# Gate logits of the MoE stage rebuilt as four column-tiled partial products, a ScalarE copy and a summing product

A Trainium2 kernel in raw Bass, reviewed for correctness before it was run.

## The reference

~~~python
import numpy as np
import jax
import jax.numpy as jnp
def _softmax(x, axis=-1):
    return jax.nn.softmax(x, axis=axis)
def _gelu(x):
    return jax.nn.gelu(x, approximate=True)
def _silu(x):
    return jax.nn.silu(x)
def _sigmoid(x):
    return jax.nn.sigmoid(x)
def _layernorm(x, axis=-1, eps=1e-05):
    m = jnp.mean(x, axis=axis, keepdims=True)
    v = jnp.var(x, axis=axis, keepdims=True)
    return (x - m) / jnp.sqrt(v + eps)
def _scatter_add(tgt, idx, src, axis=0):
    return tgt.at[idx].add(src)
def _segment_sum(src, seg, n):
    return jax.ops.segment_sum(src, seg, n)
kernel_name = 'mk_adj_ffn_d1_adj_r2_1af256'
def setup_inputs(seed: int=0):
    np.random.seed(seed)
    _w = jnp.asarray
    def _rec_inputs():
        import jax
        import jax.numpy as jnp
        _gk = jax.random.key(seed)
        x = -0.000929 + 1 * jax.random.normal(jax.random.fold_in(_gk, 1), (8192, 128), jnp.float32)
        _w = (1.0 + jnp.arange(8192, dtype=jnp.float32)) ** (-0.5)
        _w = _w / _w.mean()
        _pij = jnp.clip(0.00195312 * _w[:, None] * _w[None, :], 0.0, 1.0)
        _a = jax.random.uniform(jax.random.fold_in(_gk, 2), (8192, 8192)) < _pij
        _a = jnp.logical_or(_a, jnp.eye(8192, dtype=bool))
        _af = _a.astype(jnp.float32)
        _af = _af / jnp.maximum(_af.sum(-1, keepdims=True), 1.0)
        adj = _af
        return (x, adj)
    x, adj = _rec_inputs()
    def _L0_gnn_setup():
        import jax, jax.numpy as jnp
        import numpy as np
        from jax import lax
        D_MODEL = 128
        D_STATE = 16
        D_CONV = 4
        EXPAND = 2
        D_INNER = EXPAND * D_MODEL
        DT_RANK = (D_MODEL + 15) // 16
        N = 2048
        EPS = 1e-05
        def _mamba(h, w_in, conv_w, conv_b, w_xp, w_dt, b_dt, A_log, D_skip, w_out):
            L = h.shape[0]
            xz = h @ w_in
            xc, z = (xz[:, :D_INNER], xz[:, D_INNER:])
            xpad = jnp.pad(xc, ((D_CONV - 1, 0), (0, 0)))
            xconv = sum((xpad[k:k + L] * conv_w[:, k] for k in range(D_CONV))) + conv_b
            u = jax.nn.silu(xconv)
            dbc = u @ w_xp
            dt = jax.nn.softplus(dbc[:, :DT_RANK] @ w_dt + b_dt)
            B = dbc[:, DT_RANK:DT_RANK + D_STATE]
            C = dbc[:, DT_RANK + D_STATE:]
            A = -jnp.exp(A_log)
            dA = jnp.exp(dt[:, :, None] * A[None])
            dBu = dt[:, :, None] * B[:, None, :] * u[:, :, None]
            def step(hst, inp):
                dAt, dBut, Ct = inp
                hst = dAt * hst + dBut
                return (hst, hst @ Ct)
            _, ys = lax.scan(step, jnp.zeros((D_INNER, D_STATE), h.dtype), (dA, dBu, C))
            y = ys + u * D_skip
            y = y * jax.nn.silu(z)
            return y @ w_out
        key = jax.random.key(seed)
        ks = jax.random.split(key, 16)
        x = jax.random.normal(ks[0], (N, D_MODEL), dtype=jnp.float32)
        a = jax.random.uniform(ks[1], (N, N), dtype=jnp.float32)
        adj = a / a.sum(axis=1, keepdims=True)
        s = lambda fi, fo: 1.0 / np.sqrt(fi)
        gcn_w = jax.random.uniform(ks[2], (D_MODEL, D_MODEL), jnp.float32, -s(D_MODEL, 0), s(D_MODEL, 0))
        gcn_b = jnp.zeros((D_MODEL,), jnp.float32)
        ln_g = jnp.ones((D_MODEL,), jnp.float32)
        ln_b = jnp.zeros((D_MODEL,), jnp.float32)
        w_in = jax.random.normal(ks[3], (D_MODEL, 2 * D_INNER), jnp.float32) * s(D_MODEL, 0)
        conv_w = jax.random.normal(ks[4], (D_INNER, D_CONV), jnp.float32) * s(D_CONV, 0)
        conv_b = jnp.zeros((D_INNER,), jnp.float32)
        w_xp = jax.random.normal(ks[5], (D_INNER, DT_RANK + 2 * D_STATE), jnp.float32) * s(D_INNER, 0)
        w_dt = jax.random.normal(ks[6], (DT_RANK, D_INNER), jnp.float32) * s(DT_RANK, 0)
        b_dt = jnp.log(jnp.expm1(jnp.exp(jax.random.uniform(ks[7], (D_INNER,), jnp.float32, np.log(0.001), np.log(0.1)))))
        A_log = jnp.log(jnp.broadcast_to(jnp.arange(1, D_STATE + 1, dtype=jnp.float32), (D_INNER, D_STATE)))
        D_skip = jnp.ones((D_INNER,), jnp.float32)
        w_out = jax.random.normal(ks[8], (D_INNER, D_MODEL), jnp.float32) * s(D_INNER, 0)
        return dict(x=x, adj=adj, gcn_w=gcn_w, gcn_b=gcn_b, ln_g=ln_g, ln_b=ln_b, w_in=w_in, conv_w=conv_w, conv_b=conv_b, w_xp=w_xp, w_dt=w_dt, b_dt=b_dt, A_log=A_log, D_skip=D_skip, w_out=w_out)
    _L0_gnn_all = _L0_gnn_setup()
    _L0_gnn_in = {k: v for k, v in _L0_gnn_all.items() if k in ('gcn_w', 'gcn_b', 'ln_g', 'ln_b', 'w_in', 'conv_w', 'conv_b', 'w_xp', 'w_dt', 'b_dt', 'A_log', 'D_skip', 'w_out')}
    del _L0_gnn_all
    def _L0_ffn_setup():
        import jax, jax.numpy as jnp
        import numpy as np
        C = 128
        HID = 512
        E = 8
        TEMP = 1.0
        key = jax.random.key(seed)
        ks = jax.random.split(key, 7)
        x = jax.random.normal(ks[0], (8, 8192, C), dtype=jnp.float32)
        W1 = jax.random.normal(ks[1], (C, HID), dtype=jnp.float32) * 0.02
        b1 = jnp.zeros((HID,), dtype=jnp.float32)
        Wg = jax.random.normal(ks[2], (HID, E), dtype=jnp.float32) * 0.02
        bg = jnp.zeros((E,), dtype=jnp.float32)
        Wd = jax.random.normal(ks[3], (E, HID, C), dtype=jnp.float32) * 0.02
        bd = jnp.zeros((E, C), dtype=jnp.float32)
        return {'x': x, 'W1': W1, 'b1': b1, 'Wg': Wg, 'bg': bg, 'Wd': Wd, 'bd': bd}
    _L0_ffn_all = _L0_ffn_setup()
    _L0_ffn_in = {k: v for k, v in _L0_ffn_all.items() if k in ('W1', 'b1', 'Wg', 'bg', 'Wd', 'bd')}
    del _L0_ffn_all
    return {'x': x, 'adj': adj, 'L0_gnn_gcn_w': _L0_gnn_in['gcn_w'], 'L0_gnn_gcn_b': _L0_gnn_in['gcn_b'], 'L0_gnn_ln_g': _L0_gnn_in['ln_g'], 'L0_gnn_ln_b': _L0_gnn_in['ln_b'], 'L0_gnn_w_in': _L0_gnn_in['w_in'], 'L0_gnn_conv_w': _L0_gnn_in['conv_w'], 'L0_gnn_conv_b': _L0_gnn_in['conv_b'], 'L0_gnn_w_xp': _L0_gnn_in['w_xp'], 'L0_gnn_w_dt': _L0_gnn_in['w_dt'], 'L0_gnn_b_dt': _L0_gnn_in['b_dt'], 'L0_gnn_A_log': _L0_gnn_in['A_log'], 'L0_gnn_D_skip': _L0_gnn_in['D_skip'], 'L0_gnn_w_out': _L0_gnn_in['w_out'], 'L0_ffn_W1': _L0_ffn_in['W1'], 'L0_ffn_b1': _L0_ffn_in['b1'], 'L0_ffn_Wg': _L0_ffn_in['Wg'], 'L0_ffn_bg': _L0_ffn_in['bg'], 'L0_ffn_Wd': _L0_ffn_in['Wd'], 'L0_ffn_bd': _L0_ffn_in['bd']}
def reference(x, adj, L0_gnn_gcn_w, L0_gnn_gcn_b, L0_gnn_ln_g, L0_gnn_ln_b, L0_gnn_w_in, L0_gnn_conv_w, L0_gnn_conv_b, L0_gnn_w_xp, L0_gnn_w_dt, L0_gnn_b_dt, L0_gnn_A_log, L0_gnn_D_skip, L0_gnn_w_out, L0_ffn_W1, L0_ffn_b1, L0_ffn_Wg, L0_ffn_bg, L0_ffn_Wd, L0_ffn_bd):
    import jax
    import jax.numpy as jnp
    def _L0_gnn_ref(x, adj, gcn_w, gcn_b, ln_g, ln_b, w_in, conv_w, conv_b, w_xp, w_dt, b_dt, A_log, D_skip, w_out):
        import jax, jax.numpy as jnp
        import numpy as np
        from jax import lax
        D_MODEL = 128
        D_STATE = 16
        D_CONV = 4
        EXPAND = 2
        D_INNER = EXPAND * D_MODEL
        DT_RANK = (D_MODEL + 15) // 16
        N = 2048
        EPS = 1e-05
        def _mamba(h, w_in, conv_w, conv_b, w_xp, w_dt, b_dt, A_log, D_skip, w_out):
            L = h.shape[0]
            xz = h @ w_in
            xc, z = (xz[:, :D_INNER], xz[:, D_INNER:])
            xpad = jnp.pad(xc, ((D_CONV - 1, 0), (0, 0)))
            xconv = sum((xpad[k:k + L] * conv_w[:, k] for k in range(D_CONV))) + conv_b
            u = jax.nn.silu(xconv)
            dbc = u @ w_xp
            dt = jax.nn.softplus(dbc[:, :DT_RANK] @ w_dt + b_dt)
            B = dbc[:, DT_RANK:DT_RANK + D_STATE]
            C = dbc[:, DT_RANK + D_STATE:]
            A = -jnp.exp(A_log)
            dA = jnp.exp(dt[:, :, None] * A[None])
            dBu = dt[:, :, None] * B[:, None, :] * u[:, :, None]
            def step(hst, inp):
                dAt, dBut, Ct = inp
                hst = dAt * hst + dBut
                return (hst, hst @ Ct)
            _, ys = lax.scan(step, jnp.zeros((D_INNER, D_STATE), h.dtype), (dA, dBu, C))
            y = ys + u * D_skip
            y = y * jax.nn.silu(z)
            return y @ w_out
        h = jax.nn.relu(adj @ x @ gcn_w + gcn_b)
        mu = h.mean(-1, keepdims=True)
        var = h.var(-1, keepdims=True)
        h = (h - mu) * lax.rsqrt(var + EPS) * ln_g + ln_b
        return _mamba(h, w_in, conv_w, conv_b, w_xp, w_dt, b_dt, A_log, D_skip, w_out)
    def _L0_ffn_ref(x, W1, b1, Wg, bg, Wd, bd):
        import jax, jax.numpy as jnp
        import numpy as np
        C = 128
        HID = 512
        E = 8
        TEMP = 1.0
        orig_shape = x.shape
        xf = x.reshape(-1, orig_shape[-1])
        H = jax.nn.gelu(xf @ W1 + b1, approximate=False)
        probs = jax.nn.softmax((H @ Wg + bg) / TEMP, axis=-1)
        assign = jnp.argmax(probs, axis=-1)
        out = jnp.zeros_like(xf)
        for e in range(Wd.shape[0]):
            y = H @ Wd[e] + bd[e]
            sel = (assign == e)[:, None]
            out = out + jnp.where(sel, probs[:, e:e + 1] * y, 0.0)
        return out.reshape(orig_shape)
    x = x + _L0_gnn_ref(_layernorm(x, axis=-1), adj, L0_gnn_gcn_w, L0_gnn_gcn_b, L0_gnn_ln_g, L0_gnn_ln_b, L0_gnn_w_in, L0_gnn_conv_w, L0_gnn_conv_b, L0_gnn_w_xp, L0_gnn_w_dt, L0_gnn_b_dt, L0_gnn_A_log, L0_gnn_D_skip, L0_gnn_w_out)
    x = x + _L0_ffn_ref(_layernorm(x, axis=-1)[None], L0_ffn_W1, L0_ffn_b1, L0_ffn_Wg, L0_ffn_bg, L0_ffn_Wd, L0_ffn_bd)[0]
    return x
_drawn_inputs = setup_inputs
def setup_inputs(seed=0):
    import zlib
    import numpy as np
    out = dict(_drawn_inputs(seed))
    spreads = {'L0_gnn_gcn_b': (0.0, 0.1),
     'L0_gnn_ln_g': (1.0, 0.2),
     'L0_gnn_ln_b': (0.0, 0.1),
     'L0_gnn_conv_b': (0.0, 0.1),
     'L0_gnn_D_skip': (1.0, 0.2),
     'L0_ffn_b1': (0.0, 0.8),
     'L0_ffn_bg': (0.0, 0.461),
     'L0_ffn_bd': (0.0, 0.626)}
    factors = {'L0_ffn_W1': 5.371, 'L0_ffn_Wg': 5.303, 'L0_ffn_Wd': 7.124}
    for name, (base, spread) in spreads.items():
        noise = np.random.default_rng([zlib.crc32(name.encode()), seed]).standard_normal(out[name].shape)
        drawn = base * np.exp(spread * noise) if base else spread * noise
        out[name] = jnp.asarray(drawn.astype(out[name].dtype))
    for name, factor in factors.items():
        out[name] = (out[name] * factor).astype(out[name].dtype)
    return out
~~~

## The kernel before

This version passed the check below.

Parts that the change does not touch are left out, as marked.

~~~python
from contextlib import ExitStack
import concourse.bass as bass
from concourse import mybir
P = 128
T = 512
SLOTS = 16
GROUP = 2
RING = 4
BC_RING = 4
EPS = 1e-5
TAPS = 4
EXPERTS = 8
PICKS = 4
FLUSH = 5
REC = 2 * P + 2
OUT_SLOTS = (0, 10, 11, 12)
EVEN = (2,) * SLOTS
SHARE = (3, 3, 2, 3, 2, 2, 2, 1, 2, 2, 0, 3, 2, 3, 0, 2)
MAIN = {-2: EVEN, -1: (0, 1, 1, 0, 0, 1, 0, 0, 5, 1, 0, 1, 1, 1, 1, 0),
        0: (0, 0, 0, 0, 0, 0, 1, 2, 2, 2, 3, 2, 2, 3, 3, 3),
        1: (0, 0, 0, 2, 2, 2, 2, 2, 2, 2, 2, 2, 2, 2, 2, 2),
        2: (0, 0, 2, 2, 2, 2, 2, 2, 2, 2, 2, 2, 2, 2, 2, 2),
        3: (0, 3, 2, 2, 2, 2, 2, 2, 2, 2, 2, 2, 2, 2, 2, 3)}
LEAD = {0: (4, 3, 3, 3, 3, 3), 1: (4, 3, 2), 2: (3, 3), 3: (4,)}
FRONT = {0: (6, 6, 7, 7, 8, 8, 9, 10, 11, 12, 12, 13, 14, 15, 15, 15),
# ... lines 26 to 28 left out
ALU = mybir.AluOpType
ACT = mybir.ActivationFunctionType
# ... lines 31 to 34 left out
AX = mybir.AxisListType.X
EXP_LN_SET = "natural_log_exp_and_others"
COLS = {}
# ... lines 38 to 42 left out
NCOLS = _at
def gnn_mamba_moe(nc, x_rows, x_cols, adj, vecs, consts, sel, gcn_w, w_in, w_xp, w_dt, w_out, W1, Wg, Wd, bd, out):
    J = x_rows.shape[1]
    N = x_cols.shape[1]
    TILES = N // T
    GROUPS = J // GROUP
    BLOCKS = T // P
    BATCHES = TILES - 4
    SPACE = EXPERTS * 2048
    AREAS, PARTS = 4, 8
    assert TILES % 2 == 0 and TILES >= 6 and GROUPS % RING == 0 and GROUP * GROUPS == J
    with ExitStack() as ctx:
        def sb(name, shape, dt=F32):
            return ctx.enter_context(nc.sbuf_tensor(name, shape, dt))
        def bank(name, n=1):
            return ctx.enter_context(nc.psum_tensor(name, [P, n, T], F32))
        vec_sb = sb("vec_sb", [P, NCOLS])
        const_sb = sb("const_sb", [P, 3, P])
        ident, center, mean = const_sb[:, 0, :], const_sb[:, 1, :], const_sb[:, 2, :]
        gcn_sb = sb("gcn_sb", [P, P])
        win_sb = sb("win_sb", [P, 4, P])
        w1_sb = sb("w1_sb", [P, 4, P])
        wxp_sb = sb("wxp_sb", [P, 2, P])
        wdt_sb = sb("wdt_sb", [40, 2, P])
        wout_sb = sb("wout_sb", [P, 2, P])
        wg_sb = sb("wg_sb", [P, 4, EXPERTS])
        negA = sb("negA", [P, 2, SLOTS])
        xz_bias = sb("xz_bias", [P, 4])
        eps_col = sb("eps_col", [P, 1])
        nodes = sb("nodes", [P, J, P])
        ring = sb("ring", [P, RING, GROUP, T])
        front_a = sb("front_a", [P, T])
        front_b = sb("front_b", [P, T])
        conv_in = sb("conv_in", [P, 2, TAPS - 1 + T])
        z_sb = sb("z_sb", [P, 2, 2, T])
        u_sb = sb("u_sb", [P, 2, T])
        soft = sb("soft", [P, 2, T])
        dt_sb = sb("dt_sb", [P, 2, 2, T])
# ... lines 81 to 84 left out
        bc_dram = nc.dram_tensor("bc_dram", (2, SLOTS, 2, T), F32)
# ... lines 86 to 93 left out
        H = sb("H", [P, 4, T])
# ... lines 95 to 103 left out
        bins = nc.dram_tensor("bins", (SPACE + 1, REC), F32)
        wd_rows = nc.dram_tensor("wd_rows", (EXPERTS, P, 4 * P + P // 2), F32)
# ... lines 106 to 180 left out
            return ap.rearrange("p b c -> p (b c)")
        def over_blocks(ap):
            return ap.unsqueeze(1).broadcast_to([P, BLOCKS, EXPERTS])
        PER = {}
        def sem(name, per=1):
            s = ctx.enter_context(nc.semaphore(name))
            PER[name] = per
            return s
        weights_in = sem("weights_in")
        node_in = [sem(f"node_in{n}") for n in range(8)]
        ring_in = [sem(f"ring_in{r}") for r in range(RING)]
        adj_used = sem("adj_used", GROUPS)
        table_in, last_in, part_step, part_in = sem("table_in"), sem("last_in"), sem("part_step"), sem("part_in")
        zero_in = [sem(f"zero_in{n}") for n in range(AREAS)]
        start_v, start_a, start_p, start_c = sem("start_v"), sem("start_a"), sem("start_p"), sem("start_c")
        node_sum, node_cen, node_sq, node_var, node_ready = (
            sem("node_sum"), sem("node_cen"), sem("node_sq"), sem("node_var"), sem("node_ready"))
        node_ln, node_rstd = sem("node_ln"), sem("node_rstd")
        agg_ready, gcn_done, gcn_ready = sem("agg_ready"), sem("gcn_done"), sem("gcn_ready")
        cen_done, sq_ready, var_done = sem("cen_done"), sem("sq_ready"), sem("var_done")
        ln_ready, rstd_ready, hn_ready = sem("ln_ready"), sem("rstd_ready"), sem("hn_ready")
        xz_done, xz_ready, tail_ready = sem("xz_done", 4), sem("xz_ready", 4), sem("tail_ready")
        conv_first, conv_step = sem("conv_first", 2), sem("conv_step", 2 * (TAPS - 1))
        u_ready, dbc_done = sem("u_ready"), sem("dbc_done")
        rows_ready, low_ready, rows_out = sem("rows_ready"), sem("low_ready"), sem("rows_out", 16)
# ... lines 206 to 254 left out
                    at = first + sum(counts[:s])
                    found += [(tile, g) for g in range(at, at + (counts[s] if s < len(counts) else 0))]
                tile += 1
            return found
        def next_state(s, mamba, front):
            if s + 1 < SLOTS:
                return ((0, s + 1),) if mamba else ()
            return ((1, 0),) if front else ()
        block = ctx.enter_context(nc.Block())
        @block.sync
        def _(sp):
            def small_weights():
                for dst, src in ((vec_sb[:], vecs), (const_sb[:], consts), (gcn_sb[:], gcn_w), (win_sb[:], w_in),
                                 (wxp_sb[:], w_xp), (wdt_sb[:], w_dt[0:40]), (wout_sb[:], w_out), (w1_sb[:], W1), (wg_sb[:], Wg),
                                 (H[0:EXPERTS, 0, 0:P], bd[0:EXPERTS, 0])):
                    sp.dma_start(dst, src).then_inc(weights_in, 16)
            def expert_row(e):
                sp.dma_start(wd_rows.ap()[e, :, 0:4 * P].rearrange("p (k c) -> p k c", k=4), Wd[:, :, e]
                             ).then_inc(table_in, 16)
                sp.dma_start(wd_rows.ap()[e, :, 4 * P:], bd[e:e + 1, 0, 0:P // 2].broadcast_to([P, P // 2])
                             ).then_inc(table_in, 16)
                if e == 0:
                    sp.wait_ge(start_c, 10)
                    sp.dma_start(bins.ap()[SPACE:], got[0:1, 0, 0]).then_inc(last_in, 16)
            def clear_bins(n):
                area, part = n // PARTS, n % PARTS
# ... lines 281 to 285 left out
            def load_experts(dst, slot, done):
                for j in range(PICKS):
                    e = sp.value_load(owner[0:1, slot, j:j + 1], min_val=0, max_val=EXPERTS - 1)
                    sp.dma_start(dst[:, j], wd_rows.ap()[bass.ds(e, 1)].rearrange("a p n -> p (a n)")
                                 ).then_inc(done, 16)
            def body(i, p, adjacency, front, mamba, ffn, scatter, batch, late):
                c = Count(sp, i)
                q = 1 - p
                if i == TILES - 2:
                    sp.wait_ge(adj_used, GROUPS * TILES)
                    sp.dma_start(wd_dense, Wd).then_inc(dense_in, 16)
                    sp.dma_start(bd_cells, bd[0:BLOCKS * EXPERTS].rearrange("p b c -> p (b c)")).then_inc(dense_in, 16)
                for s in range(SLOTS):
                    for tile, g in groups_at(i, s):
# ... lines 300 to 312 left out
                    if s == 0 and i == 4:
                        sp.wait_ge(table_in, 16 * 2 * EXPERTS)
                        sp.wait_ge(part_step, 6)
                        sp.dma_start(wd_rows.ap()[:, 0:3, 4 * P:],
                                     bd_parts[:].bitcast(F32)).then_inc(part_in, 16)
                    if s == 7 and batch:
                        sp.wait_ge(part_in, 16)
                        c.wait(by_done, -6, PICKS)
                        c.wait(ctrl_step, -4, 13)
# ... lines 322 to 329 left out
            for f in range(FLUSH):
                k = BATCHES + f
                if f != 2:
                    Count(sp, k).wait(by_done, -2 if f < 2 else -3, PICKS)
                sp.wait_ge(flush_step, 20 * f + 20)
                load_experts(experts_of(f), 2 + f, wd_late_in[f])
            sp.wait_ge(sum_step, 1 + 9 * BLOCKS)
            sp.dma_start(out[(TILES - 1) * T:, :].rearrange("(b p) c -> p b c", p=P), sums).then_inc(last_out, 16)
            for r in range(2):
                sp.wait_ge(out_in[r], 16 * PICKS * ((BATCHES + FLUSH + 1 - r) // 2))
            sp.wait_ge(last_out, 16)
        @block.gpsimd
        def _(pool):
# ... lines 343 to 436 left out
        def _(act):
# ... lines 438 to 449 left out
                if e:
                    act.wait_ge(node_var, e)
                    rstd = row_rstd[:, (e - 1) * part:e * part]
                    nc.scalar.activation(rstd, rstd, ACT.Ln, bias=eps_col[:, 0:1], scale=1.0 / P).then_inc(node_ln, 1)
                    act.wait_ge(node_ln, e)
                    nc.scalar.activation(rstd, rstd, ACT.Exp, scale=-0.5).then_inc(node_rstd, 1)
            act.wait_ge(weights_in, 16 * 10)
            nc.scalar.activation(negA[:].rearrange("p a b -> p (a b)"), vec("A_log", 0, 32), ACT.Exp
                                 ).then_inc(start_a, 1)
            act.wait_ge(start_p, 1)
            nc.scalar.copy(xz_bias[:], ps_y[:, 0, 0:4]).then_inc(start_a, 1)
            act.wait_ge(start_a, 2)
            def body(i, p, adjacency, front, mamba, ffn, scatter, batch, late):
                c = Count(act, i)
                q = 1 - p
                fast = ffn and not front
                f = FRONT.get(i, range(SLOTS))
                def keep_state(s):
                    for d, t, live in ((0, s - 1, mamba), (-1, SLOTS - 1, ffn)):
                        if live and (t >= 0 if d == 0 else s == 0):
                            c.wait(scan_ready, d, t + 1)
                            nc.scalar.copy(state[:, :, t:t + 1], hidden[:, t % 2, :, T - 1:T]).then_inc(state_ready, 1)
                def exp_decay(s):
                    for d, t in next_state(s, mamba, front):
                        c.wait(dt_ready, d, 1)
# ... lines 475 to 484 left out
                            c.wait(hc_ready, d, t - BC_RING + 1)
                            act.dma_start(bc_ring[:, t % BC_RING],
                                          bc_dram.ap()[p if d == 0 else q, t:t + 1].broadcast_to([P, 2, T])
                                          ).then_inc(bc_in[t % BC_RING], 16)
                for s in range(SLOTS):
                    keep_state(s)
                    if front and s == f[0]:
                        c.wait(adj_used, 1, GROUPS)
                        c.wait(xz_done, 1, 0)
                        nc.scalar.copy(front_a[:], ps_adj[:, 0]).then_inc(agg_ready, 1)
                    if front and s == f[1]:
                        c.wait(gcn_done, 1, 1)
                        nc.scalar.activation(front_b[:], ps_f[:, 0], ACT.Relu, bias=vec("gcn_b")
                                             ).then_inc(gcn_ready, 1)
                    if front and s == f[2]:
                        c.wait(cen_done, 1, 1)
                        nc.scalar.activation(front_a[:], ps_f[:, 0], ACT.Square).then_inc(sq_ready, 1)
                    if front and s == f[3]:
                        c.wait(var_done, 1, 1)
                        nc.scalar.activation(front_b[:], ps_f[:, 1], ACT.Ln, bias=eps_col[:, 0:1]).then_inc(ln_ready, 1)
                        c.wait(ln_ready, 1, 1)
                        nc.scalar.activation(front_b[:], front_b[:], ACT.Exp, scale=-0.5).then_inc(rstd_ready, 1)
                    if ffn and s == (2 if fast else 4):
                        c.wait(stat_step, -1, 2 * BLOCKS)
                        nc.scalar.activation(rstd2[:], moments[:, :, 1], ACT.Ln, bias=eps_col[:, 0:1]
# ... lines 510 to 517 left out
                    if ffn and s == (4 if fast else 6):
                        c.wait(xt_done, -1, 1)
                        nc.scalar.copy(xn_cols, ps_y[:, 0]).then_inc(xt_ready, 1)
                    if front and s == f[6]:
                        c.wait(conv_step, 1, 0)
# ... lines 523 to 549 left out
                    if ffn and s == (5 if fast else 8):
                        c.wait(h_done, -1, 4)
                        for k in (3, 0, 1, 2):
                            nc.scalar.activation(H[:, k], h_bank(k), ACT.Gelu, bias=vec("b1", k)
                                                 ).then_inc(h_ready, 1)
                    if front and s == f[8] or ffn and s == (5 if fast else 8):
                        act.preload_act_table_set(EXP_LN_SET)
                    if front and s == f[9]:
                        c.wait(dbc_done, 1, 1)
                        c.wait(rows_out, 1, 0)
                        nc.scalar.copy(rows_sb[:], ps_f[96:128, 0]).then_inc(rows_ready, 1)
                        c.wait(dt_done, 1, 0)
                        nc.scalar.copy(low_sb[:], ps_f[0:40, 0]).then_inc(low_ready, 1)
                        c.wait(rows_ready, 1, 1)
                        act.dma_start(bc_dram.ap()[q].rearrange("s h n -> h s n"), rows_sb[:]).then_inc(rows_out, 16)
                    if batch and s == 10:
                        c.wait(bt_done, -4, 1)
                        c.wait(bh_done, -5, 4)
                        nc.scalar.copy(bt_sb[:], ps_e[:, 0]).then_inc(bt_ready, 1)
                    if front and s == f[11]:
                        c.wait(wout_done, 0, 0)
# ... lines 571 to 587 left out
                        nc.scalar.activation(expo[:], logit[:], ACT.Exp).then_inc(expo_ready, 1)
                    if batch and s in (11, 13):
                        if s == 11:
                            c.wait(by_done, -5, PICKS)
                        for k in (s - 11, s - 10):
                            c.wait(bh_done, -4, k + 1)
                            nc.scalar.activation(H2[:, k], ps_e[:, 1 - k % 2], ACT.Gelu, bias=vec("b1", k)
                                                 ).then_inc(bh_ready, 1)
                        act.preload_act_table_set(EXP_LN_SET)
                    if not (s in (8, 11, 13) or fast and s == 5):
                        exp_decay(s)
                    fetch_rows(s)
            bodies(act, body)
            def columns(f):
                c = Count(act, BATCHES + f)
                cols, _, bank = lane_of(f)
                c.wait(bt_done, 0, 1)
                c.wait(bh_done, -2, 4)
                nc.scalar.copy(cols[:], bank[:, 0]).then_inc(bt_ready, 1)
            def gelu(f, ks):
                c = Count(act, BATCHES + f)
                _, hid, bank = lane_of(f)
                c.wait(by_done, -2, PICKS)
                for k in ks:
                    c.wait(bh_done, 0, k + 1)
# ... lines 613 to 622 left out
            c.wait(stat_step, -1, 2 * BLOCKS + 1)
            for b in range(BLOCKS):
                nc.scalar.activation(xn_rows[:, 1, b], x1_rows[:, 1, b], ACT.Identity,
                                     bias=shift[:, b:b + 1], scale=rstd2[:, b:b + 1]).then_inc(xn_ready, 1)
            c.wait(xt_done, -1, 1)
            nc.scalar.copy(xn_cols, ps_y[:, 0]).then_inc(xt_ready, 1)
            for k in range(4):
                c.wait(h_done, -1, k + 1)
                nc.scalar.activation(H[:, k], dense_bank(k), ACT.Gelu, bias=vec("b1", k)).then_inc(h_ready, 1)
            columns(1)
            gelu(1, (0, 1))
            gelu(1, (2, 3))
            c.wait(gate_step, -1, 3)
            nc.scalar.activation(expo[:], logit[:], ACT.Exp).then_inc(expo_ready, 1)
            columns(2)
            gelu(2, (0, 1))
            act.wait_ge(coef_t_done, 1)
            nc.scalar.copy(coef_t[:], ps_y[0:BLOCKS * EXPERTS, 0, 0:P]).then_inc(coef_t_ready, 1)
            gelu(2, (2, 3))
            for f in (3, 4):
                columns(f)
                gelu(f, (0, 1))
                gelu(f, (2, 3))
        @block.vector
        def _(dve):
            nc.vector.memset(got[0:1, 0, 0], 0.0).then_inc(start_v, 1)
            nc.vector.memset(state[:], 0.0).then_inc(start_v, 1)
            nc.vector.memset(conv_in[:], 0.0).then_inc(start_v, 1)
            nc.vector.memset(eps_col[:], EPS).then_inc(start_v, 1)
            nc.vector.memset(unit_row[:], 1.0).then_inc(start_v, 1)
            nc.vector.memset(ones[:], float(EXPERTS)).then_inc(start_v, 1)
            dve.wait_ge(start_c, 9)
            nc.vector.tensor_scalar(tri[:], bt_sb[:, 0:P], lane[:, 0:1], float(EXPERTS), ALU.is_gt, ALU.mult).then_inc(start_v, 1)
            nc.vector.tensor_copy(tail[:], head[:]).then_inc(start_v, 1)
            part = J // 8
            def rows(ap, e):
                return ap[:, e * part:(e + 1) * part].unsqueeze(2).broadcast_to([P, part, P])
            for e in range(10):
                if e < 8:
                    block_ = nodes[:, e * part:(e + 1) * part]
                    dve.wait_ge(node_in[e], 16)
                    nc.vector.reduce_sum(row_sum[:, e * part:(e + 1) * part], block_, AX).then_inc(node_sum, 1)
                    dve.wait_ge(node_sum, e + 1)
                    nc.vector.scalar_tensor_tensor(out=block_, in0=rows(row_sum, e), scalar=-1.0 / P, in1=block_,
                                                   op0=ALU.mult, op1=ALU.add).then_inc(node_cen, 1)
                if 1 <= e < 9:
                    dve.wait_ge(node_sq, e)
                    nc.vector.reduce_sum(row_rstd[:, (e - 1) * part:e * part], scratch((e - 1) % 2, part), AX
                                         ).then_inc(node_var, 1)
                if e >= 2:
                    block_ = nodes[:, (e - 2) * part:(e - 1) * part]
                    dve.wait_ge(node_rstd, e - 1)
                    nc.vector.tensor_tensor(block_, block_, rows(row_rstd, e - 2), ALU.mult).then_inc(node_ready, 1)
            dve.wait_ge(weights_in, 16 * 10)
            dve.wait_ge(start_a, 1)
            nc.vector.tensor_scalar_mul(negA[:], negA[:], -1.0).then_inc(start_v, 1)
            dve.wait_ge(start_p, 1)
            nc.vector.tensor_scalar_mul(win_sb[:], win_sb[:], vec("ln_g")).then_inc(start_v, 1)
            rest = H[0:EXPERTS, 0, 0:P]
            nc.vector.tensor_scalar_mul(rest, rest, 1.0 / EXPERTS).then_inc(part_step, 1)
            for n in range(3):
                dve.wait_ge(part_step, 2 * n + 1)
                nc.vector.tensor_copy(bd_parts[:, n], rest).then_inc(part_step, 1)
                if n < 2:
                    dve.wait_ge(part_step, 2 * n + 2)
                    nc.vector.tensor_tensor(rest, rest, bd_parts[:, n], ALU.subtract).then_inc(part_step, 1)
            dve.wait_ge(start_v, 10)
            dve.wait_ge(part_step, 6)
            def control(c, d, r, flush):
                mark = flush_step if flush else ctrl_step
                def after(n):
                    if flush:
                        dve.wait_ge(flush_step, 20 * d + n)
                    else:
                        c.wait(ctrl_step, d, n)
                nc.vector.tensor_tensor(cand[:], over_picks(head[:]), offset[:], ALU.add).then_inc(mark, 1)
                after(1)
                nc.vector.scalar_tensor_tensor(out=has[:], in0=cand[:], scalar=float(EXPERTS * (1 if flush else P)),
                                               in1=over_picks(tail[:]), op0=ALU.add, op1=ALU.is_le
                                               ).then_inc(mark, 1)
                after(2)
# ... lines 704 to 718 left out
                nc.vector.scalar_tensor_tensor(out=head[:], in0=taken[:], scalar=float(EXPERTS * P), in1=head[:],
                                               op0=ALU.mult, op1=ALU.add).then_inc(mark, 1)
                after(9)
                nc.vector.tensor_scalar(row_at[:, r], first_f[:, 0], lane8[:, 0:1], None, ALU.add).then_inc(mark, 1)
                after(11)
                nc.vector.tensor_scalar(owner[:, r], row_at[:, r], EXPERTS - 1, None, ALU.bitwise_and
# ... lines 725 to 742 left out
            def finish(c, d, r, rows, bank):
# ... lines 744 to 746 left out
                for j in range(PICKS):
                    nc.vector.scalar_tensor_tensor(out=o_sb[:, r, j], in0=bank[:, j * P:(j + 1) * P],
                                                   scalar=rows[:, j, 2 * P:2 * P + 1], in1=rows[:, j, P:2 * P],
                                                   op0=ALU.mult, op1=ALU.add).then_inc(o_ready, 1)
            def destinations(c, d):
                c.wait(rank_done, d, 1)
                c.wait(scat_in, d - 1, 16 * BLOCKS)
                counts = ps_y[:, 0, 0:BLOCKS * EXPERTS].rearrange("p (b e) -> p b e", b=BLOCKS)
                nc.vector.tensor_tensor(place[:], counts, over_blocks(tail[:]), ALU.add).then_inc(dest_step, 1)
                c.wait(dest_step, d, 1)
                nc.vector.tensor_tensor(place[:], place[:], pick_bf[:], ALU.mult).then_inc(dest_step, 1)
# ... lines 758 to 764 left out
                nc.vector.tensor_tensor(tail[:], ps_y[:, 0, BLOCKS * EXPERTS:(BLOCKS + 1) * EXPERTS], tail[:],
                                        ALU.add).then_inc(dest_step, 1)
            def residual(c, q):
                c.wait(wout_done, -1, 1)
                c.wait(x_in, -1, 16)
                c.wait(scat_in, -3, 16 * BLOCKS)
                nc.vector.tensor_tensor(x1_rows[:, q], ps_y[:, 0].rearrange("p (b c) -> p b c", b=BLOCKS),
                                        x_tile[:], ALU.add).then_inc(x1_ready, 1)
                c.wait(x1_ready, -1, 1)
                for b in range(BLOCKS):
# ... lines 775 to 907 left out
            def combine(u):
                b, half = u // 2, u % 2
                dve.wait_ge(unit_done, u + 1)
                for n in range(4):
                    e = 4 * half + n
                    at = 1 + 9 * b + e
                    dve.wait_ge(sum_step, max(at - 1, 1))
                    src, w = dense_bank(u % 3)[:, n * P:(n + 1) * P], coef[:, b, e:e + 1]
                    if e == 1:
# ... lines 917 to 922 left out
                if half:
                    dve.wait_ge(sum_step, 1 + 9 * b + 8)
                    nc.vector.tensor_tensor(sums[:, b], sums[:, b], odd_sum, ALU.add).then_inc(sum_step, 1)
            c = Count(dve, TILES)
            gated(c, 1)
# ... lines 928 to 938 left out
            finish_late(1)
            dve.wait_ge(base_done, 1)
            nc.vector.tensor_tensor(sums, ps_y[:, 0].rearrange("p (b c) -> p b c", b=BLOCKS), x1_rows[:, 1], ALU.add
                                    ).then_inc(sum_step, 1)
# ... lines 943 to 954 left out
        def _(pe):
            def product(dst, pairs):
                for n, (stationary, moving) in enumerate(pairs):
                    last = nc.tensor.matmul(dst, stationary, moving, start=(n == 0), stop=(n == len(pairs) - 1))
                return last
            def bias_product():
                pe.wait_ge(weights_in, 16 * 10)
                for k in range(4):
                    last = nc.tensor.matmul(ps_y[:, 0, k:k + 1], win_sb[:, k], vec("ln_b"), start=True, stop=True)
                last.then_inc(start_p, 1)
            def transpose(rows, bank):
                for j in range(PICKS):
                    last = nc.tensor.transpose(bank[:, j * P:(j + 1) * P], rows[:, j, 0:P], ident)
                last.then_inc(bt_done, 1)
            def experts(hid, weights, bank):
                for j in range(PICKS):
# ... lines 971 to 979 left out
                                     start=False, stop=(b == BLOCKS - 1))
                product(ps_y[:, 0, n:n + EXPERTS], [(ones[:], pick_bf[:, b]) for b in range(BLOCKS)]
                        ).then_inc(rank_done, 1)
            def residual_product():
                for b in range(BLOCKS):
                    last = product(ps_y[:, 0, b * P:(b + 1) * P],
                                   [(y_gated[:, h, b * P:(b + 1) * P], wout_sb[:, h]) for h in range(2)])
                last.then_inc(wout_done, 1)
            def token_columns(q):
                for b in range(BLOCKS):
                    last = nc.tensor.transpose(ps_y[:, 0, b * P:(b + 1) * P], xn_rows[:, q, b], ident)
                last.then_inc(xt_done, 1)
            def logits():
                for b in range(BLOCKS):
                    last = product(ps_y[:, 0, b * EXPERTS:(b + 1) * EXPERTS],
                                   [(H[:, k, b * P:(b + 1) * P], wg_sb[:, k]) for k in range(4)])
                last.then_inc(logit_done, 1)
            def body(i, p, adjacency, front, mamba, ffn, scatter, batch, late):
                c = Count(pe, i)
                q = 1 - p
                fast = ffn and not front
                f = FRONT.get(i, range(SLOTS))
                for s in range(SLOTS):
                    for tile, g in groups_at(i, s):
                        if (tile, g) == (0, GROUPS // 4):
                            bias_product()
                        if g == 0 and tile > 0:
                            pe.wait_ge(agg_ready, tile)
                        pe.wait_ge(ring_in[g % RING], (tile * (GROUPS // RING) + g // RING + 1) * 16)
                        if tile == 0 and g % (GROUPS // 8) == 0:
                            pe.wait_ge(node_ready, g // (GROUPS // 8) + 1)
                        for m in (GROUP * g, GROUP * g + 1):
                            last = nc.tensor.matmul(ps_adj[:, 0], nodes[:, m], ring[:, g % RING, m % GROUP],
                                                    start=(m == 0), stop=(m == J - 1))
                        last.then_inc(adj_used, 1)
                    if front and s == f[0]:
                        if i == -1:
                            pe.wait_ge(start_a, 2)
                            pe.wait_ge(start_v, 10)
                        c.wait(agg_ready, 1, 1)
                        c.wait(dt_ready, 1, 0)
                        product(ps_f[:, 0], [(gcn_sb[:], front_a[:])]).then_inc(gcn_done, 1)
                    if front and s == f[1]:
                        c.wait(gcn_ready, 1, 1)
                        product(ps_f[:, 0], [(center, front_b[:])]).then_inc(cen_done, 1)
                    if front and s == f[2]:
                        c.wait(sq_ready, 1, 1)
                        product(ps_f[:, 1], [(mean, front_a[:])]).then_inc(var_done, 1)
                    if ffn and s == 2:
                        c.wait(y_ready, -1, 1)
# ... lines 1030 to 1034 left out
                    if front and s == f[5]:
                        c.wait(hn_ready, 1, 1)
                        for k in range(2):
                            product(ps_f[:, k], [(win_sb[:, k], front_a[:])]).then_inc(xz_done, 1)
                    if front and s == f[6]:
                        for k in range(2):
                            c.wait(xz_ready, 1, k + 1)
                            product(ps_f[:, k], [(win_sb[:, 2 + k], front_a[:])]).then_inc(xz_done, 1)
                    if ffn and s == 7:
                        c.wait(xt_ready, -1, 1)
                        c.wait(bh_ready, -5, 4)
                        c.wait(o_ready, -5, PICKS + 1)
                        for k in range(4):
                            if k == 3:
                                c.wait(xz_ready, 1 if front else 0, 4 if front else 0)
                            product(h_bank(k), [(w1_sb[:, k], xn_cols)]).then_inc(h_done, 1)
                    if front and s == f[8]:
                        c.wait(u_ready, 1, 1)
                        product(ps_f[:, 0], [(wxp_sb[:, h], u_sb[:, h]) for h in range(2)]
                                ).then_inc(dbc_done, 1)
                    if front and s == f[9]:
                        c.wait(low_ready, 1, 1)
                        if ffn:
                            c.wait(h_ready, -1, 1)
                        c.wait(rows_ready, 1, 1)
                        for h in range(2):
                            product(ps_f[:, 1 - h], [(wdt_sb[32 * h:32 * h + 8, h], low_sb[32 * h:32 * h + 8])]
                                    ).then_inc(dt_done, 1)
                    if fast and s == 9:
                        c.wait(gate_step, -1, 8)
                        rank()
                    if batch and s == 9:
                        c.landed(row_in, -4, p)
                        c.wait(h_ready, -1, 4)
                        transpose(got[:, p], ps_e[:, 0])
                    if ffn and s == (8 if fast else 10):
                        c.wait(h_ready, -1, 4)
                        logits()
                    if batch and s in (10, 12):
                        if s == 10:
                            c.wait(bt_ready, -4, 1)
                            c.wait(o_ready, -5, PICKS + 1)
                        for k in (s - 10, s - 9):
                            if s == 12:
                                c.wait(bh_ready, -4, k - 1)
                            product(ps_e[:, 1 - k % 2], [(w1_sb[:, k], bt_sb[:])]).then_inc(bh_done, 1)
                    if batch and s == 14:
                        c.wait(bh_ready, -4, 4)
                        c.landed(wd_in, -4, p)
                        experts(H2, wd_ring[:, p], ps_e[:, 1])
                    if ffn and not fast and s == 15:
# ... lines 1086 to 1088 left out
            def columns(f):
                c = Count(pe, BATCHES + f)
                pe.wait_ge(row_late[f], 16 * PICKS)
                c.wait(bh_ready, -2, 4)
                c.wait(o_ready, -2, PICKS + 1)
                transpose(rows_of(f), lane_of(f)[2][:, 0])
            def hidden_units(f, ks):
# ... lines 1096 to 1098 left out
                for k in ks:
                    if k > 1:
                        c.wait(bh_ready, 0, k - 1)
                    product(bank[:, 1 - k % 2], [(w1_sb[:, k], cols[:])]).then_inc(bh_done, 1)
            def expert(f):
                Count(pe, BATCHES + f).wait(bh_ready, 0, 4)
                pe.wait_ge(wd_late_in[f], 16 * PICKS)
                experts(lane_of(f)[1], experts_of(f), lane_of(f)[2][:, 1])
            def unit(u):
                b, half = u // 2, u % 2
                if u >= 3:
                    v = u - 3
                    pe.wait_ge(sum_step, 1 + 9 * (v // 2) + 4 * (v % 2) + 4)
                product(dense_bank(u % 3), [(H[:, k, b * P:(b + 1) * P],
                                             wd_dense[:, k, 4 * half:4 * half + 4].rearrange("p e c -> p (e c)"))
# ... lines 1114 to 1117 left out
            c.wait(y_ready, -1, 1)
            c.wait(dest_step, -2, 6)
            residual_product()
            hidden_units(0, (2, 3))
            expert(0)
            c.wait(xn_ready, -1, BLOCKS)
            token_columns(1)
            c.wait(xt_ready, -1, 1)
            for k in range(4):
                product(dense_bank(k), [(w1_sb[:, k], xn_cols)]).then_inc(h_done, 1)
            columns(1)
            hidden_units(1, (0, 1))
            c.wait(h_ready, -1, 4)
            logits()
            hidden_units(1, (2, 3))
            expert(1)
            columns(2)
            hidden_units(2, (0, 1))
            pe.wait_ge(coef_ready, 1)
            nc.tensor.transpose(ps_y[0:BLOCKS * EXPERTS, 0, 0:P], cells(coef[:]), ident).then_inc(coef_t_done, 1)
            hidden_units(2, (2, 3))
            pe.wait_ge(coef_t_ready, 1)
            pe.wait_ge(dense_in, 32)
            product(ps_y[:, 0], [(coef_t[:], bd_cells)]).then_inc(base_done, 1)
            unit(0)
            unit(1)
# ... lines 1144 to 1158 left out
def kernel(**inputs):
# ... lines 1160 to 1165 left out
    N, D = x.shape
    J = N // P
# ... lines 1168 to 1182 left out
    sel = np.tile(np.eye(32), (3, 1)).astype(ml_dtypes.bfloat16)
# ... lines 1184 to 1205 left out
    args = [nc.dram_tensor(k, v.shape, mybir.dt.from_np(v.dtype), kind="ExternalInput").ap()
            for k, v in arrays.items()]
    out = nc.dram_tensor("out", (N, D), F32, kind="ExternalOutput").ap()
# ... lines 1209 to 1212 left out
~~~

## The change

The gate logits used to take sixteen products, each with a slice of H as the stationary operand and only eight moving columns. The new version keeps the gate weights stationary, padded to 32 columns, and streams all 512 tokens of each H chunk, so the four chunks land in the four partition quadrants of `ps_y`. ScalarE copies that bank into `front_b`. Four short products against `pick_sum`, a stack of four 8-wide identities, then add the quarters and put tokens back on partitions.

~~~diff
--- before.py
+++ after.py
@@ -64,9 +64,10 @@
         w1_sb = sb("w1_sb", [P, 4, P])
         wxp_sb = sb("wxp_sb", [P, 2, P])
         wdt_sb = sb("wdt_sb", [40, 2, P])
         wout_sb = sb("wout_sb", [P, 2, P])
-        wg_sb = sb("wg_sb", [P, 4, EXPERTS])
+        wg_sb = sb("wg_sb", [P, 4, P // 4])
+        pick_sum = sb("pick_sum", [P, EXPERTS])
         negA = sb("negA", [P, 2, SLOTS])
         xz_bias = sb("xz_bias", [P, 4])
         eps_col = sb("eps_col", [P, 1])
         nodes = sb("nodes", [P, J, P])
@@ -189,8 +190,10 @@
         weights_in = sem("weights_in")
         node_in = [sem(f"node_in{n}") for n in range(8)]
         ring_in = [sem(f"ring_in{r}") for r in range(RING)]
         adj_used = sem("adj_used", GROUPS)
+        pad_ready, sum_ready = sem("pad_ready"), sem("sum_ready")
+        part_logits, cols_ready = sem("part_logits"), sem("cols_ready")
         table_in, last_in, part_step, part_in = sem("table_in"), sem("last_in"), sem("part_step"), sem("part_in")
         zero_in = [sem(f"zero_in{n}") for n in range(AREAS)]
         start_v, start_a, start_p, start_c = sem("start_v"), sem("start_a"), sem("start_p"), sem("start_c")
         node_sum, node_cen, node_sq, node_var, node_ready = (
@@ -263,10 +266,11 @@
         block = ctx.enter_context(nc.Block())
         @block.sync
         def _(sp):
             def small_weights():
+                sp.wait_ge(pad_ready, 1)
                 for dst, src in ((vec_sb[:], vecs), (const_sb[:], consts), (gcn_sb[:], gcn_w), (win_sb[:], w_in),
-                                 (wxp_sb[:], w_xp), (wdt_sb[:], w_dt[0:40]), (wout_sb[:], w_out), (w1_sb[:], W1), (wg_sb[:], Wg),
+                                 (wxp_sb[:], w_xp), (wdt_sb[:], w_dt[0:40]), (wout_sb[:], w_out), (w1_sb[:], W1), (wg_sb[:, :, 0:EXPERTS], Wg),
                                  (H[0:EXPERTS, 0, 0:P], bd[0:EXPERTS, 0])):
                     sp.dma_start(dst, src).then_inc(weights_in, 16)
             def expert_row(e):
                 sp.dma_start(wd_rows.ap()[e, :, 0:4 * P].rearrange("p (k c) -> p k c", k=4), Wd[:, :, e]
@@ -458,8 +462,13 @@
                                  ).then_inc(start_a, 1)
             act.wait_ge(start_p, 1)
             nc.scalar.copy(xz_bias[:], ps_y[:, 0, 0:4]).then_inc(start_a, 1)
             act.wait_ge(start_a, 2)
+            def logit_columns(c, front):
+                c.wait(part_logits, -1, 1)
+                if front:
+                    c.wait(hn_ready, 1, 1)
+                nc.scalar.copy(front_b[:], ps_y[:, 0]).then_inc(cols_ready, 1)
             def body(i, p, adjacency, front, mamba, ffn, scatter, batch, late):
                 c = Count(act, i)
                 q = 1 - p
                 fast = ffn and not front
@@ -493,8 +502,9 @@
                         c.wait(xz_done, 1, 0)
                         nc.scalar.copy(front_a[:], ps_adj[:, 0]).then_inc(agg_ready, 1)
                     if front and s == f[1]:
                         c.wait(gcn_done, 1, 1)
+                        c.wait(logit_done, -2, 1)
                         nc.scalar.activation(front_b[:], ps_f[:, 0], ACT.Relu, bias=vec("gcn_b")
                                              ).then_inc(gcn_ready, 1)
                     if front and s == f[2]:
                         c.wait(cen_done, 1, 1)
@@ -596,8 +606,10 @@
                         act.preload_act_table_set(EXP_LN_SET)
                     if not (s in (8, 11, 13) or fast and s == 5):
                         exp_decay(s)
                     fetch_rows(s)
+                    if ffn and s == (6 if fast else 10):
+                        logit_columns(c, front)
             bodies(act, body)
             def columns(f):
                 c = Count(act, BATCHES + f)
                 cols, _, bank = lane_of(f)
@@ -631,8 +643,9 @@
                 nc.scalar.activation(H[:, k], dense_bank(k), ACT.Gelu, bias=vec("b1", k)).then_inc(h_ready, 1)
             columns(1)
             gelu(1, (0, 1))
             gelu(1, (2, 3))
+            logit_columns(c, False)
             c.wait(gate_step, -1, 3)
             nc.scalar.activation(expo[:], logit[:], ACT.Exp).then_inc(expo_ready, 1)
             columns(2)
             gelu(2, (0, 1))
@@ -645,8 +658,9 @@
                 gelu(f, (2, 3))
         @block.vector
         def _(dve):
             nc.vector.memset(got[0:1, 0, 0], 0.0).then_inc(start_v, 1)
+            nc.vector.memset(wg_sb[:], 0.0).then_inc(pad_ready, 1)
             nc.vector.memset(state[:], 0.0).then_inc(start_v, 1)
             nc.vector.memset(conv_in[:], 0.0).then_inc(start_v, 1)
             nc.vector.memset(eps_col[:], EPS).then_inc(start_v, 1)
             nc.vector.memset(unit_row[:], 1.0).then_inc(start_v, 1)
@@ -677,8 +691,14 @@
             dve.wait_ge(start_a, 1)
             nc.vector.tensor_scalar_mul(negA[:], negA[:], -1.0).then_inc(start_v, 1)
             dve.wait_ge(start_p, 1)
             nc.vector.tensor_scalar_mul(win_sb[:], win_sb[:], vec("ln_g")).then_inc(start_v, 1)
+            quarter = P // 4
+            nc.vector.tensor_copy(pick_sum[:], ident[:, 0:EXPERTS]).then_inc(sum_ready, 1)
+            for k in range(1, 4):
+                dve.wait_ge(sum_ready, k)
+                nc.vector.tensor_tensor(pick_sum[:], pick_sum[:], ident[:, k * quarter:k * quarter + EXPERTS], ALU.add
+                                        ).then_inc(sum_ready, 1)
             rest = H[0:EXPERTS, 0, 0:P]
             nc.vector.tensor_scalar_mul(rest, rest, 1.0 / EXPERTS).then_inc(part_step, 1)
             for n in range(3):
                 dve.wait_ge(part_step, 2 * n + 1)
@@ -687,8 +707,9 @@
                     dve.wait_ge(part_step, 2 * n + 2)
                     nc.vector.tensor_tensor(rest, rest, bd_parts[:, n], ALU.subtract).then_inc(part_step, 1)
             dve.wait_ge(start_v, 10)
             dve.wait_ge(part_step, 6)
+            dve.wait_ge(sum_ready, 4)
             def control(c, d, r, flush):
                 mark = flush_step if flush else ctrl_step
                 def after(n):
                     if flush:
@@ -988,13 +1009,21 @@
             def token_columns(q):
                 for b in range(BLOCKS):
                     last = nc.tensor.transpose(ps_y[:, 0, b * P:(b + 1) * P], xn_rows[:, q, b], ident)
                 last.then_inc(xt_done, 1)
+            def logit_parts():
+                for k in range(4):
+                    last = product(ps_y[P // 4 * k:P // 4 * (k + 1), 0], [(wg_sb[:, k], H[:, k])])
+                last.then_inc(part_logits, 1)
             def logits():
                 for b in range(BLOCKS):
                     last = product(ps_y[:, 0, b * EXPERTS:(b + 1) * EXPERTS],
-                                   [(H[:, k, b * P:(b + 1) * P], wg_sb[:, k]) for k in range(4)])
+                                   [(front_b[:, b * P:(b + 1) * P], pick_sum[:])])
                 last.then_inc(logit_done, 1)
+            def logit_parts_of(c):
+                pe.wait_ge(sum_ready, 4)
+                c.wait(h_ready, -1, 4)
+                logit_parts()
             def body(i, p, adjacency, front, mamba, ffn, scatter, batch, late):
                 c = Count(pe, i)
                 q = 1 - p
                 fast = ffn and not front
@@ -1066,11 +1095,15 @@
                     if batch and s == 9:
                         c.landed(row_in, -4, p)
                         c.wait(h_ready, -1, 4)
                         transpose(got[:, p], ps_e[:, 0])
-                    if ffn and s == (8 if fast else 10):
-                        c.wait(h_ready, -1, 4)
+                    if ffn and s == (8 if fast else 11):
+                        if fast:
+                            logit_parts_of(c)
+                        c.wait(cols_ready, -1, 1)
                         logits()
+                    if ffn and s == 10 and not fast:
+                        logit_parts_of(c)
                     if batch and s in (10, 12):
                         if s == 10:
                             c.wait(bt_ready, -4, 1)
                             c.wait(o_ready, -5, PICKS + 1)
@@ -1126,9 +1159,10 @@
             for k in range(4):
                 product(dense_bank(k), [(w1_sb[:, k], xn_cols)]).then_inc(h_done, 1)
             columns(1)
             hidden_units(1, (0, 1))
-            c.wait(h_ready, -1, 4)
+            logit_parts_of(c)
+            c.wait(cols_ready, -1, 1)
             logits()
             hidden_units(1, (2, 3))
             expert(1)
             columns(2)
~~~

## The check

The check is the build for the chip, then a run in the instruction-level simulator with its race detector on. The run must end, and the outputs must be finite and agree with the reference within bounds. The ways it can end:

A. it passes
B. a data race: two accesses to the same memory (SBUF, PSUM or DRAM) that nothing orders, a PSUM bank conflict among them
C. a semaphore race: a wait that different increments can meet, or an increment or clear that is not ordered with a wait and can change what the wait sees
D. deadlock or hang: instructions wait on each other for ever, whether the build finds the cycle, the simulator stops, or the run times out
E. NaN or inf turns up in an output or on the way
F. wrong values: finite, but they differ from the reference by more than the check allows
G. a read of memory that was never written or still holds another tile's data, or an access out of bounds
H. the build refuses the kernel: no space, an operand or instruction that the hardware rules do not allow, or a check of the builder such as low-precision accumulation
I. the chip stops the program with an error

## The review, before the run

**Set-up.** `memset(wg_sb[:], 0.0)` raises `pad_ready`. The sync engine waits for it before the weight DMAs, so the pad cannot overwrite `Wg`. `start_v` still reaches 10, because the new memset uses its own semaphore. `pick_sum` is built after `weights_in` reaches 160. Each add waits for the previous one through `sum_ready`, and PE waits for 4. Safe.

**Shapes and values.** `wg_sb[:, k]` is [128, 32], `H[:, k]` is [128, 512] and the output is 32 partitions starting at 32k. The pads give zeros, so ScalarE's read of all of `ps_y[:, 0]` finds written, finite data. `pick_sum[32k+e, e] = 1`, so the second product sums the four quarters. Only the order of summation changes.

**PSUM bits.** Each partial is a start-and-stop product in its own quadrant. The Trainium skill's PSUM page says a first matmul clears the bits of its bank only in the quadrants it writes, so the four do not disturb one another. The outputs at partitions 32, 64 and 96 are new in the visible code. The TensorE page lists all four as legal tile positions. A small doubt about the builder remains.

**`ps_y` ordering.** `logit_parts` waits for four `h_ready`, which follows `xt_ready`, so the transposed tokens have left the bank. `logits` overwrites the bank only after `cols_ready`. Safe.

**`front_b` ordering.** With a front, `logit_columns` waits for `hn_ready`, by which time the normalisation should have finished with `front_b`. The next Relu waits for `logit_done` at -2, which is the tile whose logits ran in the previous iteration. Safe as far as the visible code shows.

**Main loop, not fast.** PE writes the parts at slot 10 after `h_ready`. ACT copies at the end of its slot 10, after `exp_decay` and `fetch_rows`. PE takes the copy at slot 11. PE's slot 7 already waits for `xz_ready` of the same front, so `hn_ready` comes earlier and cannot block ACT at slot 10. The slot of the DVE gate code is not shown.

**Main loop, fast.** ACT waits at slot 6 for PE's slot 8. PE needs only the Gelu results of ACT's slot 5 for that, so the wait ends.

**Tail.** This place deserves the least trust. PE now runs, in order:

- `hidden_units(1, (0, 1))`
- `logit_parts_of(c)`
- `c.wait(cols_ready, -1, 1)`
- `logits()`
- `hidden_units(1, (2, 3))`

ACT runs, in order:

- `gelu(1, (0, 1))`
- `gelu(1, (2, 3))`
- `logit_columns(c, False)`

`gelu` does `c.wait(bh_done, 0, k + 1)` with `Count(act, BATCHES + f)`. TILES is 16 and BATCHES is 12.

- At PE's wait, `bh_done` holds 4·12 from the loop, 4 from flush batch 0 and 2 from units 0 and 1 of batch 1, which makes 54.
- ACT's Gelu for k = 2 needs 4·13 + 3 = 55. Only `hidden_units(1, (2, 3))` raises it to 55, and PE issues that after its wait.
- PE's wait needs `cols_ready` at 16. The loop gives 15, for tiles 0 to 14. The sixteenth comes from `logit_columns(c, False)`, which ACT issues after that Gelu.

PE waits for ACT and ACT waits for PE, with no other source for either count. `logit_done` never reaches 16, so the DVE gate code stops behind it and the final store never happens. In the old order PE's logits needed only `h_ready`, so placing them ahead of units 2 and 3 was harmless. Calling `logit_columns` between the two `gelu` calls would remove the cycle.

Nothing in the values matters once the program stops there. A build refusal (column tiles, or 416 more bytes per partition) or an earlier race could come first.

A 2%, B 3%, C 1%, D 88%, E 0%, F 1%, G 1%, H 4%, I 0%

Forecast: D

## The result

The version deadlocked.

~~~text
DeadlockException: Deadlock detected!
simulate(): machine quiescent with 26 timeline(s) still parked — deadlock:
  core 0 I-12225: parked on SemWait { wait: SyncWait { sync_type: semaphore, id: 186, ant_name: Some("logit_done"), wait_mode: sem_ge_imm, wait_value: Some(16), wait_reg: None }, receive_overhead_ns: 11 }
  core 0 I-15416: parked on DeviceAcquire { device: Engine { engine: PE, component: WAIT_STAGE }, role: OTHER, parts: DeviceParts { mask: 65535, mode: 0 } }
  core 0 I-15416: parked on SemWait { wait: SyncWait { sync_type: semaphore, id: 117, ant_name: Some("cols_ready"), wait_mode: sem_ge_imm, wait_value: Some(16), wait_reg: None }, receive_overhead_ns: 29 }
  core 0 I-15417: parked on DeviceAcquire { device: Engine { engine: PE, component: WAIT_STAGE }, role: OTHER, parts: DeviceParts { mask: 65535, mode: 0 } }
  core 0 I-15418: parked on DeviceAcquire { device: Engine { engine: PE, component: WAIT_STAGE }, role: OTHER, parts: DeviceParts { mask: 65535, mode: 0 } }
  core 0 I-15419: parked on DeviceAcquire { device: Engine { engine: PE, component: WAIT_STAGE }, role: OTHER, parts: DeviceParts { mask: 65535, mode: 0 } }
  core 0 I-15421: parked on DeviceAcquire { device: Engine { engine: PE, component: WAIT_STAGE }, role: OTHER, parts: DeviceParts { mask: 65535, mode: 0 } }
  core 0 I-15812: parked on DeviceAcquire { device: Engine { engine: Activation, component: WAIT_STAGE }, role: OTHER, parts: DeviceParts { mask: 65535, mode: 0 } }
  core 0 I-1585: parked on SemWait { wait: SyncWait { sync_type: semaphore, id: 204, ant_name: Some("by_done"), wait_mode: sem_ge_imm, wait_value: Some(56), wait_reg: None }, receive_overhead_ns: 0 }
  core 0 I-3418: parked on SemWait { wait: SyncWait { sync_type: semaphore, id: 205, ant_name: Some("o_ready"), wait_mode: sem_ge_imm, wait_value: Some(70), wait_reg: None }, receive_overhead_ns: 8 }
  core 0 I-7015: parked on SemWait { wait: SyncWait { sync_type: semaphore, id: 202, ant_name: Some("bh_done"), wait_mode: sem_ge_imm, wait_value: Some(55), wait_reg: None }, receive_overhead_ns: 8 }
  core 0 I-7017: parked on DeviceAcquire { device: Engine { engine: Activation, component: WAIT_STAGE }, role: OTHER, parts: DeviceParts { mask: 65535, mode: 0 } }
  core 0 I-7019: parked on DeviceAcquire { device: Engine { engine: Activation, component: WAIT_STAGE }, role: OTHER, parts: DeviceParts { mask: 65535, mode: 0 } }
  core 0 I-7021: parked on DeviceAcquire { device: Engine { engine: Activation, component: WAIT_STAGE }, role: OTHER, parts: DeviceParts { mask: 65535, mode: 0 } }
[cut]
~~~

## The repair

A later version passed the same check. Against the failing version:

~~~diff
--- before.py
+++ after.py
@@ -637,20 +637,20 @@
                 nc.scalar.activation(xn_rows[:, 1, b], x1_rows[:, 1, b], ACT.Identity,
                                      bias=shift[:, b:b + 1], scale=rstd2[:, b:b + 1]).then_inc(xn_ready, 1)
             c.wait(xt_done, -1, 1)
             nc.scalar.copy(xn_cols, ps_y[:, 0]).then_inc(xt_ready, 1)
             for k in range(4):
                 c.wait(h_done, -1, k + 1)
                 nc.scalar.activation(H[:, k], dense_bank(k), ACT.Gelu, bias=vec("b1", k)).then_inc(h_ready, 1)
             columns(1)
             gelu(1, (0, 1))
+            logit_columns(c, False)
             gelu(1, (2, 3))
-            logit_columns(c, False)
             c.wait(gate_step, -1, 3)
             nc.scalar.activation(expo[:], logit[:], ACT.Exp).then_inc(expo_ready, 1)
             columns(2)
             gelu(2, (0, 1))
             act.wait_ge(coef_t_done, 1)
             nc.scalar.copy(coef_t[:], ps_y[0:BLOCKS * EXPERTS, 0, 0:P]).then_inc(coef_t_ready, 1)
             gelu(2, (2, 3))
             for f in (3, 4):
                 columns(f)
~~~

## Why

The fault is the order of three calls in the flush code after the loop. It lies in what two in-order engines each do before the other's next step.

PE, in code order:

- `columns(1)`
- `hidden_units(1, (0, 1))`
- `logit_parts_of(c)`
- `c.wait(cols_ready, -1, 1)`
- `logits()`
- `hidden_units(1, (2, 3))`

ACT, in code order:

- `columns(1)`
- `gelu(1, (0, 1))`
- `gelu(1, (2, 3))`
- `logit_columns(c, False)`

The holder of `cols_ready` is ACT's `logit_columns(c, False)`, which comes after `gelu(1, (2, 3))`. The holder of the next `bh_done` is PE's `hidden_units(1, (2, 3))`, which comes after the `cols_ready` wait. Each engine therefore waits for a step that the other has placed behind its own wait.

The numbers agree with the tool. `N` is 8192 and `T` is 512, so `TILES` is 16 and `BATCHES` is 12. PE's `c.wait(cols_ready, -1, 1)` at tile 16 asks for 15 + 1 = 16, and the message shows a wait on `cols_ready` with `wait_value: Some(16)`.

ACT's `gelu` uses `Count(act, BATCHES + f)`, so for f = 1 the base is 13. With four increments per batch, `c.wait(bh_done, 0, k + 1)` for k = 2 asks for 4·13 + 3 = 55. The message shows `bh_done` with `wait_value: Some(55)`. PE has by then raised 48 in the loop, 4 for flush batch 0 and 2 for units 0 and 1 of batch 1, which is 54.

The wait on `logit_done` at 16 follows from this: `logits()` stands behind the stuck PE wait. The gate code on the vector engine is left out above, so that it is this waiter is an inference. The `by_done` 56 equals the sync engine's value for f = 4, 4·13 + 4, and is likewise a waiter downstream. The owner of the `o_ready` wait at 70 is not settled. I-15416, the blocked PE instruction, is itself also listed on `WAIT_STAGE`; the other PE and Activation entries there read as instructions queued behind the two blocked ones.

The repair moves the one line `logit_columns(c, False)` between the two `gelu` calls. ACT then does k = 0 and 1, whose `bh_done` counts 53 and 54 PE has raised before its wait. It next waits for `part_logits`, which PE raises once the four `h_ready` of the last tile are in; ACT issued those Gelus earlier still.

ACT's copy raises `cols_ready` to 16, PE runs `logits()` and units 2 and 3, and ACT's second `gelu` is served. No count, buffer or wait is loosened, so the cycle is removed and not merely hidden from the check.

The rest of the change had no part in the failure. The padded `wg_sb`, `pick_sum`, the four column tiles of `ps_y`, the reuse of `front_b` and the loop slots all stayed as they were, and the repaired version passed. Which entries lie in the cut part of the message is not known, but the two waits that form the cycle are both printed.

## On a chip

Yes, it would hang there too, since the cycle lies in the order of each engine's own instructions and the semaphore waits, not in a rule of the checker. The Trainium skill's "Debugging Trainium Hangs" page lists an unsatisfiable set of semaphore waits as a cause of hangs, and such an execute ends in `NRT_TIMEOUT` or status 1204. The run on a chip was not run.

## The review in hindsight

The forecast of D was right, and so was the place. The deciding step was to write out both engines' flush order and put a number on each wait: "ACT's Gelu for k = 2 needs 4·13 + 3 = 55. Only `hidden_units(1, (2, 3))` raises it to 55, and PE issues that after its wait." The tool printed exactly those two waits, 55 and 16. The suggested cure, calling `logit_columns` between the two `gelu` calls, is the repair that passed.

The remaining doubt about a build refusal for column tiles or space is also settled: the build went through and the simulator ran to the deadlock. The review marked two points as resting on code it could not see, the slot of the vector gate code and the ordering of `front_b`, and the repaired version passed with neither changed. No flaw that affected the result shows.

## What to carry to other kernels

When a change splits one engine's step into two steps with a second engine between them, write down the program order of both engines around the new hand-off, and do it again for tail or flush code that is written by hand beside the main loop. For each new wait, find the increment that meets it and check that nothing ahead of that increment on its engine waits for something behind the new wait. A line that was harmless in the old order, such as PE's logits ahead of hidden units 2 and 3, can close a cycle once it starts to wait for a later step of the other engine.
